# Multi-scale patch embedding, attention block and top-2 mixture-of-experts layer

A Trainium2 kernel in raw Bass, and a series of changes to it. Each change is traced through the code, then its result is given.

The kernel embeds patches at three scales, runs one attention block with layer norms for each of `B` images, and then sends every token through two of `NE` experts. Each of the four compute engines calls `over_images`, a software pipeline in which step `i` prepares tokens for image `i + 1`, runs attention for image `i` and closes image `i - 1`. The tensor engine writes scores into `S`, transposed scores into `ST`, and all other per-image products into the single banks `M0` and `M1`, which the scalar and vector engines empty. Named semaphores order the engines: a compute producer raises its own by one per call and a DMA by 16, consumers wait for a count computed from the image number, and `wait_prev` guards buffer reuse. After the last image the `moe_` functions process `NTILE` tiles of expert rows with double-buffered weights and add the results into `acc_rows`.

## The inputs

The reference program's inputs, by name, type and shape:

~~~text
x: float32 [16, 3, 64, 64]
L0_tok_W0: float32 [64, 48]
L0_tok_b0: float32 [64]
L0_tok_W1: float32 [64, 192]
L0_tok_b1: float32 [64]
L0_tok_W2: float32 [64, 768]
L0_tok_b2: float32 [64]
L0_tok_Wf: float32 [192, 192]
L0_tok_bf: float32 [192]
L0_tok_idx0: int32 [4096]
L0_tok_idx1: int32 [1024]
L0_tok_idx2: int32 [256]
L0_attn_w_qkv: float32 [192, 576]
L0_attn_w_out: float32 [192, 192]
L0_attn_b_out: float32 [192]
L0_attn_ln_g: float32 [192]
L0_attn_ln_b: float32 [192]
L0_ffn_Wr: float32 [16, 192]
L0_ffn_W1: float32 [16, 192, 768]
L0_ffn_b1: float32 [16, 768]
L0_ffn_W2: float32 [16, 768, 192]
L0_ffn_b2: float32 [16, 192]
~~~

## The kernel

This version passes the check below. Parts that the changes do not touch are left out, as marked.

~~~python
import concourse.bass as bass
from concourse import mybir
from contextlib import ExitStack
def vit_tower(nc, x0, x1, x2, w0t, w1t, w2t, b012, wft, bf, idx0, idx1, idx2, w_qkv, w_out, b_out, ln_g, ln_b,
              wrt, ew1, eb1, ew2, eb2, c_ident, c_tri, c_interp1, c_interp2, c_kone, c_iota, out):
    fp32, i32 = mybir.dt.float32, mybir.dt.int32
    ALU, ACT, AX = mybir.AluOpType, mybir.ActivationFunctionType, mybir.AxisListType
    ds = bass.ds
    P = 128
    B, T, E = out.shape
    TT = T // P
    NT = B * TT
    GP = 16
    C0, C1, C2 = (a.shape[1] // B for a in (x0, x1, x2))
    T1, T2 = idx1.shape[0] // GP, idx2.shape[0] // GP
    EM = w0t.shape[1]
    KH = E // 2
    HD, HEADS = 16, E // 16
    U, HU = 4, HEADS // 4
    G = HEADS // 4
    NX1, NX2 = GP * C1 // KH, GP * C2 // KH
    NE, DM, FF = ew1.shape
    FC = FF // P
    TOPK = 2
    NTILE = TOPK * NT + NE - 1
    ROW = E + 2
    ID, GATE = E, E + 1
    EPS = 1e-5
    SCALE = 1.0 / HD ** 0.5
    HILO = 512 // P
    xs_d = nc.dram_tensor("slot_rows", (NTILE * P, ROW), fp32).ap()
    acc_d = nc.dram_tensor("acc_rows", (NT * P + P, E), fp32).ap()
    ctx = ExitStack()
    with ctx:
        def sb(name, shape, dt=fp32):
            return ctx.enter_context(nc.sbuf_tensor(name, shape, dt))
        def ps(name, shape):
            return ctx.enter_context(nc.psum_tensor(name, shape, fp32))
        def sem(name):
            return ctx.enter_context(nc.semaphore(name))
        ident = sb("ident", [P, P])
        tri = sb("tri", [P, P])
        ones = sb("ones", [P, P])
        kone = sb("kone", [P, 1])
        mhalf = sb("mhalf", [P, TT])
        epsc = sb("epsc", [P, TT])
        m1c = sb("m1c", [T1, T])
        m2c = sb("m2c", [T2, T])
        w0s = sb("w0s", [GP * C0, EM])
        w1s = sb("w1s", [KH, NX1, EM])
        w2s = sb("w2s", [KH, NX2, EM])
        bias01 = sb("bias01", [P, 1])
        bias2 = sb("bias2", [EM, 1])
        wfa = sb("wfa", [P, E])
        wfb = sb("wfb", [EM + 1, E])
        wq = sb("wq", [KH, 2, G * P])
        wk = sb("wk", [KH, 2, G * P])
        wv = sb("wv", [KH, 2, E])
        wo = sb("wo", [KH, 2, E])
        wr = sb("wr", [KH, 2, NE])
        bout_b = sb("bout_b", [P, E])
        lng_b = sb("lng_b", [P, E])
        lnb_b = sb("lnb_b", [P, E])
        i0 = sb("i0", [P, TT, GP], i32)
        i1 = sb("i1", [T1, GP], i32)
        i2 = sb("i2", [T2, GP], i32)
        n_shared = GP * B * (C2 + C1 + TT * C0)
        shared = sb("shared", [P, n_shared])
        def carve():
            at = [0]
            def part(shape, dt=fp32):
                n = 1
                for d in shape[1:]:
                    n *= d
                a = shared[0:shape[0], at[0]:at[0] + n]
                at[0] += n
                assert at[0] <= n_shared
                if dt != fp32:
                    a = a.bitcast(dt)
                names = "abcd"[:len(shape) - 1]
# ... lines 81 to 125 left out
        var3 = sb("var3", [P, TT])
        xrow = sb("xrow", [P, NT, ROW])
        x2T = sb("x2T", [KH, 2 * T])
        lg = sb("lg", [P, NT, NE])
        x2c = sb("x2c", [P, TT, E])
        padrow = sb("padrow", [P, ROW])
        late = carve()
        iota = sb("iota", [P, NTILE])
        r_mx = late([P, NT])
        r_ls = late([P, NT, NE])
        r_p = late([P, NT, NE])
        r_sum = late([P, NT])
        r_gate = [late([P, NT]) for k in range(2)]
        r_eq = late([P, NT, NE])
        r_key = late([P, NT, NE])
        r_km = late([P, NT])
        r_hot = [late([P, NT, NE]) for k in range(2)]
        r_cnt = late([P, NT, NE])
        r_ta = [late([P, NT, NE]) for k in range(2)]
        r_sl = late([P, NT, NE])
        r_ci = late([P, NE], i32)
        r_ti = late([P, NE], i32)
        r_tn = late([P, NE])
        r_te = [late([P, NE]) for k in range(2)]
        r_base = late([P, NE])
        r_slf = late([P, NT])
        slot = [late([P, NT], i32) for k in range(2)]
        r_tt = late([P, NTILE, NE])
        r_tf = late([P, NTILE])
        tab = late([P, NTILE], i32)
        w1b = [late([KH + 1, 2, FF]) for p in range(2)]
        w2b = [late([P, FC, E]) for p in range(2)]
        b2b = [late([P, E]) for p in range(2)]
        xt = [late([P, E]) for p in range(2)]
        meta = [late([P, ROW - E]) for p in range(2)]
        xtT = [late([KH + 1, 2, P]) for p in range(2)]
        hT = [late([P, FF]) for p in range(2)]
        ysum = [late([P, E]) for p in range(2)]
        yg8 = [late([P, E]) for p in range(2)]
        BK = ps("BK", [P, 8, 512])
        S, ST, M0, M1 = BK[:, 0:HU, :], BK[:, HU:2 * HU, :], BK[:, 6, :], BK[:, 7, :]
        H = [BK[:, 2 * p:2 * p + 2, :].rearrange("p b n -> p (b n)")[:, 0:FF] for p in range(2)]
        XT = [BK[:, 4 + p, :] for p in range(2)]
        Y = [BK[:, 6 + p, 0:E] for p in range(2)]
        names = ("ld_const ld_idx0 ld_idx1 ld_idx2 ga0 ga1 ga2 ld_w dve_init pool_init pool_zero ld_pad pool_xs "
                 "pe_xT pe_o12 pe_y pe_h pe_x1T pe_q01 pe_q2k0 pe_k12 pe_v pe_s pe_nmT pe_st pe_pv "
                 "pe_oT pe_onT pe_yat pe_x2T pe_lg act_xT act_o12 act_y act_x1T act_q01 act_q2k0 act_exp "
                 "act_oT act_onT act_x2T dve_max dve_qa dve_on dve_rden dve_h dve_st1 dve_mv1 dve_x1 dve_k12 dve_v "
                 "dve_yb dve_st2 dve_mv2 dve_yn dve_st3 dve_mv3 dve_x2 dve_lg pool_rs1 pool_rs2 pool_rs3 "
                 "pool_var1 pool_var2 pool_var3 pool_ln pool_h2 pool_r st_acc "
                 "r_dve r_ls r_exp r_cnt pe_rank pe_tot r_slot r_gate1 r_gate2 r_tab sc1 sc2 "
                 "m_x0 m_x1 m_wa0 m_wa1 m_wb0 m_wb1 m_b0 m_b1 m_tr m_xT m_s1 m_gelu m_s2 m_y m_yg m_add m_meta0 m_meta1 out_done").split()
        s = {n: sem(n) for n in names}
        n_const = 20 * 16
        block = ctx.enter_context(nc.Block())
        def over_images(eng, step):
            step(-1, 1, True, False, False)
            step(0, 0, True, True, False)
            with eng.Fori(0, (B - 2) // 2) as k:
                step(2 * k + 1, 1, True, True, True)
                step(2 * k + 2, 0, True, True, True)
            step(B - 1, (B - 1) % 2, False, True, True)
            step(B, B % 2, False, False, True)
        def apart(eng):
            eng.wait_ge(s["ld_const"], n_const)
        def wait_prev(eng, which, count):
            if not (isinstance(count, int) and count <= 0):
                eng.wait_ge(which, count)
        def moe_loads(sp):
            sp.wait_ge(s["r_tab"], 1)
            sp.wait_ge(s["sc2"], 16 * NT)
            sp.wait_ge(s["sc1"], 16 * NT)
            def load(t, k, p):
                e = sp.value_load(tab[0:1, ds(t, 1)], min_val=0, max_val=NE - 1)
                wait_prev(sp, s["m_tr"], t - 1)
                sp.dma_start(xt[p][:, :], xs_d[ds(t * P, P), 0:E]).then_inc(s[f"m_x{p}"], 16)
                wait_prev(sp, s["m_s1"], t - 1)
                sp.dma_start(w1b[p][0:KH, :, :], ew1[ds(e, 1), :, :].rearrange("a (c p) f -> p (a c) f", p=KH)) \
                    .then_inc(s[f"m_wa{p}"], 16)
                sp.dma_start(w1b[p][KH:KH + 1, 1, :], eb1[ds(e, 1), :]).then_inc(s[f"m_wa{p}"], 16)
                wait_prev(sp, s["m_s2"], t - 1)
                sp.dma_start(w2b[p][:, :, :], ew2[ds(e, 1), :, :].rearrange("a (c p) d -> p (a c) d", p=P)) \
                    .then_inc(s[f"m_wb{p}"], 16)
                wait_prev(sp, s["m_y"], t - 1)
                sp.dma_start(b2b[p][:, :], eb2[ds(e, 1), :].rearrange("a d -> (a d)").partition_broadcast(P)) \
                    .then_inc(s[f"m_b{p}"], 16)
            load(0, 0, 0)
            load(1, 0, 1)
            with sp.Fori(1, NTILE // 2) as k:
                load(2 * k, k, 0)
                load(2 * k + 1, k, 1)
            load(NTILE - 1, NTILE // 2, 0)
            sp.wait_ge(s["m_add"], 16 * NTILE)
            sp.dma_start(out.rearrange("b t e -> (b t) e"), acc_d[0:NT * P, :]).then_inc(s["out_done"], 16)
            sp.wait_ge(s["out_done"], 16)
        def moe_tensor(pe):
            pe.wait_ge(s["r_cnt"], 1)
            f = r_cnt[:, :, :].rearrange("p t e -> p (t e)")
            nc.tensor.matmul(M0, tri[:, :], f, start=True, stop=True).then_inc(s["pe_rank"], 1)
            nc.tensor.matmul(M1, ones[:, :], f, start=True, stop=True).then_inc(s["pe_tot"], 1)
            def rows_T(t, k, p):
                pe.wait_ge(s[f"m_x{p}"], 16 * k + 16)
                wait_prev(pe, s["m_xT"], t - 1)
                for c in range(2):
                    last = nc.tensor.matmul(XT[p][0:KH, c * P:(c + 1) * P], xt[p][:, c * KH:(c + 1) * KH],
                                            ident[:, :], start=True, stop=True, is_transpose=True)
                last.then_inc(s["m_tr"], 1)
            def up(t, k, p):
                pe.wait_ge(s["m_xT"], t + 1)
                pe.wait_ge(s[f"m_wa{p}"], 32 * k + 32)
                wait_prev(pe, s["m_gelu"], t - 1)
                for c in range(FC):
                    o = H[p][:, c * P:(c + 1) * P]
                    nc.tensor.matmul(o, w1b[p][0:KH, 0, c * P:(c + 1) * P], xtT[p][0:KH, 0, :], start=True, stop=False)
                    last = nc.tensor.matmul(o, w1b[p][:, 1, c * P:(c + 1) * P], xtT[p][:, 1, :],
                                            start=False, stop=True)
                last.then_inc(s["m_s1"], 1)
            def down(t, k, p):
# ... lines 244 to 258 left out
            down(1, 0, 1)
            with pe.Fori(1, (NTILE - 3) // 2) as k:
                up(2 * k + 1, k, 1)
                rows_T(2 * k + 2, k + 1, 0)
# ... lines 263 to 273 left out
        def moe_scalar(act):
            act.wait_ge(s["r_ls"], 1)
            nc.scalar.activation(r_p[:, :, :], r_ls[:, :, :], ACT.Exp).then_inc(s["r_exp"], 1)
            def gelu(t, k, p):
                act.wait_ge(s["m_s1"], t + 1)
                wait_prev(act, s["m_s2"], t - 1)
                nc.scalar.activation(hT[p][:, :], H[p], ACT.Gelu).then_inc(s["m_gelu"], 1)
            gelu(0, 0, 0)
            gelu(1, 0, 1)
            with act.Fori(1, NTILE // 2) as k:
                gelu(2 * k, k, 0)
                gelu(2 * k + 1, k, 1)
            gelu(NTILE - 1, NTILE // 2, 0)
        def moe_vector(dve):
            done = [0]
            def then(ins):
                done[0] += 1
                ins.then_inc(s["r_dve"], 1)
                dve.wait_ge(s["r_dve"], done[0])
            def over_e(a):
                return a.unsqueeze(2).to_broadcast([P, NT, NE])
            V = nc.vector
# ... lines 296 to 350 left out
            def rows_T(t, k, p):
                dve.wait_ge(s["m_tr"], t + 1)
                wait_prev(dve, s["m_s1"], t - 1)
                V.tensor_copy(xtT[p][0:KH, :, :], XT[p][0:KH, 0:2 * P].rearrange("p (c t) -> p c t", c=2)) \
                    .then_inc(s["m_xT"], 1)
            def biased(t, k, p):
                dve.wait_ge(s["m_s2"], t + 1)
                dve.wait_ge(s[f"m_b{p}"], 16 * k + 16)
                wait_prev(dve, s["m_yg"], t - 1)
                V.tensor_tensor(ysum[p][:, :], Y[p], b2b[p][:, :], ALU.add).then_inc(s["m_y"], 1)
# ... lines 361 to 365 left out
            biased(1, 0, 1)
            with dve.Fori(1, (NTILE - 3) // 2) as k:
                rows_T(2 * k + 2, k + 1, 0)
                biased(2 * k, k, 0)
# ... lines 370 to 376 left out
        def moe_gpsimd(pool):
# ... lines 378 to 389 left out
            def load_meta(t, p):
                pool.dma_start(meta[p][:, :], xs_d[ds(t * P, P), E:ROW]).then_inc(s[f"m_meta{p}"], 16)
            def add(t, k, p, more=True):
                pool.wait_ge(s["m_y"], t + 1)
                pool.wait_ge(s[f"m_meta{p}"], 16 * k + 16)
# ... lines 395 to 397 left out
                if more:
                    load_meta(t + 1, 1 - p)
                apart(pool)
                pool.wait_ge(s["m_yg"], t + 1)
                nc.gpsimd.indirect_dma_start(acc_d, bass.IndirectOffsetOnAxis(meta[p][:, 0:1].bitcast(i32), 0),
                                             yg8[p][:, :], None, compute_op=ALU.add).then_inc(s["m_add"], 16)
            pool.wait_ge(s["sc2"], 16 * NT)
            pool.wait_ge(s["sc1"], 16 * NT)
            load_meta(0, 0)
            add(0, 0, 0)
            add(1, 0, 1)
            with pool.Fori(1, NTILE // 2) as k:
                add(2 * k, k, 0)
                add(2 * k + 1, k, 1)
            add(NTILE - 1, NTILE // 2, 0, more=False)
        @block.sync
        def _(sp):
            sp.dma_start(i0[:, :, :], idx0.rearrange("(c p g) -> p c g", c=TT, g=GP)).then_inc(s["ld_idx0"], 16)
            sp.dma_start(i2[:, :], idx2.rearrange("(p g) -> p g", g=GP)).then_inc(s["ld_idx2"], 16)
            sp.dma_start(i1[:, :], idx1.rearrange("(p g) -> p g", g=GP)).then_inc(s["ld_idx1"], 16)
            consts = [
                (ident[:, :], c_ident), (tri[:, :], c_tri), (kone[:, :], c_kone), (m1c[:, :], c_interp1),
                (m2c[:, :], c_interp2), (iota[:, :], c_iota), (w0s[:, :], w0t),
                (w1s[:, :, :], w1t.rearrange("(c p) e -> p c e", p=KH)),
                (w2s[:, :, :], w2t.rearrange("(c p) e -> p c e", p=KH)),
                (bias01[:, :], b012[0:P, :]), (bias2[:, :], b012[P:P + EM, :]),
                (wfa[:, :], wft[0:P, :]), (wfb[0:EM, :], wft[P:E, :]), (wfb[EM:EM + 1, :], bf),
                (wv[:, :, :], w_qkv[:, 2 * E:3 * E].rearrange("(c p) n -> p c n", p=KH)),
                (wo[:, :, :], w_out.rearrange("(c p) n -> p c n", p=KH)),
                (wr[:, :, :], wrt.rearrange("(c p) n -> p c n", p=KH)),
                (bout_b[:, :], b_out.partition_broadcast(P)), (lng_b[:, :], ln_g.partition_broadcast(P)),
                (lnb_b[:, :], ln_b.partition_broadcast(P)),
            ]
            for dst, src in consts:
                sp.dma_start(dst, src).then_inc(s["ld_const"], 16)
            sp.wait_ge(s["dve_init"], 1)
            for dst, at in ((wq, 0), (wk, E)):
                for c in range(2):
                    sp.dma_start(dst[:, c, :].rearrange("p (h d) -> p h d", d=32)[:, :, 0:HD],
                                 w_qkv[c * KH:(c + 1) * KH, at:at + E].rearrange("p (h d) -> p h d", d=HD)) \
                        .then_inc(s["ld_w"], 16)
            sp.wait_ge(s["pool_init"], 3)
            sp.dma_start(xs_d.rearrange("(t p) n -> p t n", p=P),
                         padrow[:, :].unsqueeze(1).to_broadcast([P, NTILE, ROW])).then_inc(s["ld_pad"], 16)
            sp.dma_start(acc_d[NT * P:NT * P + P, :], padrow[:, 0:E]).then_inc(s["ld_pad"], 16)
            with sp.Fori(0, B) as j:
                sp.wait_ge(s["pool_r"], j + 1)
                sp.dma_start(acc_d[ds(j * T, T), :].rearrange("(t p) e -> p t e", p=P),
                             hr[:, ds(TT * j, TT), :]).then_inc(s["st_acc"], 16)
            moe_loads(sp)
        @block.tensor
        def _(pe):
            pe.wait_ge(s["ld_const"], n_const)
            pe.wait_ge(s["ld_w"], 64)
            pe.wait_ge(s["dve_init"], 2)
            def transpose(dst, src, n):
                return nc.tensor.matmul(dst, src, ident[0:n, 0:n], start=True, stop=True, is_transpose=True)
            def f_xT(n):
                for c in range(TT):
                    transpose(M0[0:GP * C0, c * P:(c + 1) * P], xs0[:, c, :, :].rearrange("p g c -> p (g c)"), P)
                f = xs1[:, :, :].rearrange("p g c -> p (g c)")
                for c in range(NX1):
                    transpose(M0[0:KH, T + c * T1:T + (c + 1) * T1], f[:, c * KH:(c + 1) * KH], T1)
                f = xs2[:, :, :].rearrange("p g c -> p (g c)")
                at = T + NX1 * T1
                for c in range(NX2):
                    last = transpose(M0[0:KH, at + c * T2:at + (c + 1) * T2], f[:, c * KH:(c + 1) * KH], T2)
                last.then_inc(s["pe_xT"], 1)
            def f_o12(n):
                pe.wait_ge(s["act_xT"], n + 1)
                for c in range(NX1):
                    nc.tensor.matmul(M0[0:T1, 0:EM], x12T[:, c * T1:(c + 1) * T1], w1s[:, c, :],
                                     start=(c == 0), stop=(c == NX1 - 1))
                at = NX1 * T1
                for c in range(NX2):
                    last = nc.tensor.matmul(M0[0:T2, EM:2 * EM], x12T[:, at + c * T2:at + (c + 1) * T2],
                                            w2s[:, c, :], start=(c == 0), stop=(c == NX2 - 1))
                last.then_inc(s["pe_o12"], 1)
            def f_y(n):
                apart(pe)
                pe.wait_ge(s["act_o12"], n + 1)
                nc.tensor.matmul(M0[0:EM, 0:T], w0s[:, :], x0T[:, :], start=True, stop=True)
                nc.tensor.matmul(M0[EM:2 * EM, 0:T], o12[:, 0:EM], m1c[:, :], start=True, stop=True)
                nc.tensor.matmul(M0[0:EM, T:2 * T], o12[0:T2, EM:2 * EM], m2c[:, :], start=True, stop=True) \
                    .then_inc(s["pe_y"], 1)
            def f_h(n):
                pe.wait_ge(s["act_y"], n + 1)
                for c in range(TT):
                    o = M0[:, c * E:(c + 1) * E]
                    nc.tensor.matmul(o, y01[:, c * P:(c + 1) * P], wfa[:, :], start=True, stop=False)
                    last = nc.tensor.matmul(o, y2[:, c * P:(c + 1) * P], wfb[:, :], start=False, stop=True)
                last.then_inc(s["pe_h"], 1)
            def f_x1T(n):
                pe.wait_ge(s["dve_x1"], n + 1)
                for c in range(2):
                    for t in range(TT):
                        last = transpose(M0[0:KH, (c * TT + t) * P:(c * TT + t + 1) * P],
                                         xn1[:, t, c * KH:(c + 1) * KH], P)
                last.then_inc(s["pe_x1T"], 1)
            def project(dst, w, g):
                for c in range(2):
                    last = nc.tensor.matmul(dst, w[:, c, g * P:(g + 1) * P], x1T[:, c, :],
                                            start=(c == 0), stop=(c == 1))
                return last
            def f_q01(n):
                pe.wait_ge(s["act_x1T"], n + 1)
                project(M0[:, 0:T], wq, 0)
                project(M0[:, T:2 * T], wq, 1).then_inc(s["pe_q01"], 1)
            def f_q2k0(n):
                pe.wait_ge(s["act_q01"], n + 1)
                project(M0[:, 0:T], wq, 2)
                project(M0[:, T:2 * T], wk, 0).then_inc(s["pe_q2k0"], 1)
            def f_k12(n):
                pe.wait_ge(s["act_q2k0"], n + 1)
                project(M0[:, 0:T], wk, 1)
                project(M0[:, T:2 * T], wk, 2).then_inc(s["pe_k12"], 1)
# ... lines 514 to 520 left out
            def a_s(i, p, u):
# ... lines 522 to 525 left out
                for t in range(TT):
                    for a in range(HU):
                        g, r = divmod(HU * u + a, 4)
                        rows = slice(32 * r, 32 * r + 32)
                        last = nc.tensor.matmul(S[:, a, t * T:(t + 1) * T], qT[p][rows, g, t * P:(t + 1) * P],
                                                kT[p][rows, g, :], start=True, stop=True)
                last.then_inc(s["pe_s"], 1)
            def a_nmT(i, g):
                pe.wait_ge(s["dve_max"], U * i + g + 2)
                for t in range(TT):
                    last = transpose(M1[:, t * P:(t + 1) * P],
                                     negmax[:, t, 4 * g:4 * g + 4, :].rearrange("p h d -> p (h d)"), P)
                last.then_inc(s["pe_nmT"], 1)
            def a_st(i, p, u):
                pe.wait_ge(s["dve_qa"], G * i + min(u + 1, G))
                wait_prev(pe, s["act_exp"], U * i + u)
                for t in range(TT):
                    for a in range(HU):
                        g, r = divmod(HU * u + a, 4)
                        rows = slice(32 * r, 32 * r + 32)
                        last = nc.tensor.matmul(ST[:, a, t * T:(t + 1) * T], kT[p][rows, g, t * P:(t + 1) * P],
                                                qa[rows, g, :], start=True, stop=True)
                last.then_inc(s["pe_st"], 1)
            def a_pv(i, p, u):
# ... lines 550 to 558 left out
            def b_oT(j, t):
                if t == 0:
                    pe.wait_ge(s["act_oT"], U * j + U)
                else:
                    pe.wait_ge(s["dve_on"], TT * j + t)
                for u in range(U):
                    last = transpose(M1[:, u * HU * 32:(u + 1) * HU * 32], oT[:, u, t * P:(t + 1) * P], HU * 32)
                last.then_inc(s["pe_oT"], 1)
            def b_onT(j):
                pe.wait_ge(s["dve_on"], TT * j + TT)
                for c in range(2):
                    for t in range(TT):
                        f = on[:, t, :, :].rearrange("p h d -> p (h d)")
                        last = transpose(M1[0:KH, (c * TT + t) * P:(c * TT + t + 1) * P],
                                         f[:, c * KH:(c + 1) * KH], P)
                last.then_inc(s["pe_onT"], 1)
            def b_y(j):
                pe.wait_ge(s["act_onT"], j + 1)
                for t in range(TT):
                    for c in range(2):
                        last = nc.tensor.matmul(M1[:, t * E:(t + 1) * E],
                                                onT[:, (c * TT + t) * P:(c * TT + t + 1) * P], wo[:, c, :],
                                                start=(c == 0), stop=(c == 1))
                last.then_inc(s["pe_yat"], 1)
            def b_x2T(j):
                pe.wait_ge(s["dve_x2"], j + 1)
                for c in range(2):
                    for t in range(TT):
                        last = transpose(M1[0:KH, (c * TT + t) * P:(c * TT + t + 1) * P],
                                         x2c[:, t, c * KH:(c + 1) * KH], P)
                last.then_inc(s["pe_x2T"], 1)
            def b_lg(j):
                pe.wait_ge(s["act_x2T"], j + 1)
                for t in range(TT):
                    for c in range(2):
                        last = nc.tensor.matmul(M1[:, t * NE:(t + 1) * NE],
                                                x2T[:, (c * TT + t) * P:(c * TT + t + 1) * P], wr[:, c, :],
                                                start=(c == 0), stop=(c == 1))
                last.then_inc(s["pe_lg"], 1)
            def step(i, p, tok, att, clo):
                n, j = i + 1, i - 1
                if att:
                    a_s(i, p, 0)
                if clo:
                    b_oT(j, 0)
                if att:
                    a_s(i, p, 1)
                if clo:
                    b_oT(j, 1)
                if att:
                    if clo:
                        pe.wait_ge(s["dve_on"], TT * j + TT)
                    if tok:
                        pe.wait_ge(s["dve_v"], n)
                        pe.wait_ge(s["pool_xs"], n + 1)
                    a_nmT(i, 0)
                if tok:
                    if not att:
                        pe.wait_ge(s["pool_xs"], n + 1)
                    f_xT(n)
                if att:
                    a_st(i, p, 0)
                    a_s(i, p, 2)
                if tok:
                    f_o12(n)
                if clo:
                    if att:
                        pe.wait_ge(s["dve_qa"], G * i + 1)
                    b_onT(j)
                if att:
                    pe.wait_ge(s["act_onT"], j + 1) if clo else pe.wait_ge(s["dve_qa"], G * i + 1)
                    a_nmT(i, 1)
                    a_st(i, p, 1)
                if tok:
                    f_y(n)
                if att:
                    pe.wait_ge(s["dve_qa"], G * i + 2)
                    a_pv(i, p, 0)
                    a_s(i, p, 3)
                if clo:
                    if att:
                        pe.wait_ge(s["act_oT"], U * i + 1)
                    b_y(j)
                if tok:
                    f_h(n)
                if att:
                    pe.wait_ge(s["dve_yb"], j + 1) if clo else pe.wait_ge(s["act_oT"], U * i + 1)
                    a_nmT(i, 2)
                    a_st(i, p, 2)
                    pe.wait_ge(s["dve_qa"], G * i + 3)
                    a_pv(i, p, 1)
                    a_st(i, p, 3)
                if tok:
                    f_x1T(n)
                if att:
                    pe.wait_ge(s["act_oT"], U * i + 2)
                    a_pv(i, p, 2)
                if tok:
                    f_q01(n)
                    f_q2k0(n)
                if att:
                    pe.wait_ge(s["act_oT"], U * i + 3)
                    a_pv(i, p, 3)
                if tok:
                    f_k12(n)
                if clo:
                    pe.wait_ge(s["act_oT"], U * i + 4) if att else pe.wait_ge(s["dve_yb"], j + 1)
                    b_x2T(j)
                    b_lg(j)
                if tok:
                    f_v(n)
                if clo and att:
                    pe.wait_ge(s["dve_lg"], j + 1)
            over_images(pe, step)
            moe_tensor(pe)
        @block.scalar
        def _(act):
            act.wait_ge(s["ld_const"], n_const)
            def f_xT(n):
                act.wait_ge(s["pe_xT"], n + 1)
                wait_prev(act, s["pe_y"], n)
                nc.scalar.activation(x0T[:, :], M0[0:GP * C0, 0:T], ACT.Copy)
                nc.scalar.activation(x12T[:, :], M0[0:KH, T:2 * T], ACT.Copy).then_inc(s["act_xT"], 1)
            def f_o12(n):
                act.wait_ge(s["pe_o12"], n + 1)
                nc.scalar.activation(o12[:, 0:EM], M0[0:T1, 0:EM], ACT.Copy)
                nc.scalar.activation(o12[0:T2, EM:2 * EM], M0[0:T2, EM:2 * EM], ACT.Copy) \
                    .then_inc(s["act_o12"], 1)
            def f_y(n):
                act.wait_ge(s["pe_y"], n + 1)
                wait_prev(act, s["pe_h"], n)
                nc.scalar.activation(y01[:, :], M0[:, 0:T], ACT.Identity, bias=bias01[:, :])
                nc.scalar.activation(y2[0:EM, :], M0[0:EM, T:2 * T], ACT.Identity, bias=bias2[:, :]) \
                    .then_inc(s["act_y"], 1)
            def f_x1T(n):
                act.wait_ge(s["pe_x1T"], n + 1)
                wait_prev(act, s["pe_v"], n)
                nc.scalar.activation(x1T[:, :, :].rearrange("p c t -> p (c t)"), M0[0:KH, :], ACT.Copy) \
                    .then_inc(s["act_x1T"], 1)
# ... lines 698 to 704 left out
            def f_q2k0(n, p):
                act.wait_ge(s["pe_q2k0"], n + 1)
                nc.scalar.activation(qT[p][:, 2, :], M0[:, 0:T], ACT.Copy, scale=SCALE)
                nc.scalar.activation(kT[p][:, 0, :], M0[:, T:2 * T], ACT.Identity, bias=kone[:, :]) \
                    .then_inc(s["act_q2k0"], 1)
            def a_exp(i, u):
                act.wait_ge(s["pe_st"], U * i + u + 1)
                wait_prev(act, s["pe_pv"], U * i + u - 1)
                nc.scalar.activation(pT[u % 2][:, :, :], ST[:, :, :], ACT.Exp).then_inc(s["act_exp"], 1)
            def a_oT(i, u):
                act.wait_ge(s["pe_pv"], U * i + u + 1)
                if u == 0:
                    wait_prev(act, s["pe_oT"], TT * i)
                nc.scalar.activation(oT[:, u, :], M1[0:HU * 32, 0:T], ACT.Copy).then_inc(s["act_oT"], 1)
            def b_onT(j):
                act.wait_ge(s["pe_onT"], j + 1)
                wait_prev(act, s["pe_yat"], j)
                nc.scalar.activation(onT[:, :], M1[0:KH, :], ACT.Copy).then_inc(s["act_onT"], 1)
            def b_x2T(j):
                act.wait_ge(s["pe_x2T"], j + 1)
                wait_prev(act, s["pe_lg"], j)
                nc.scalar.activation(x2T[:, :], M1[0:KH, :], ACT.Copy).then_inc(s["act_x2T"], 1)
            def step(i, p, tok, att, clo):
                n, j = i + 1, i - 1
                if tok:
                    f_xT(n)
                if att:
                    a_exp(i, 0)
                if tok:
                    f_o12(n)
                if clo:
                    b_onT(j)
                if att:
                    a_exp(i, 1)
                if tok:
                    f_y(n)
                if att:
                    a_oT(i, 0)
                    a_exp(i, 2)
                    a_oT(i, 1)
                    a_exp(i, 3)
                if tok:
                    f_x1T(n)
                if att:
                    a_oT(i, 2)
                if tok:
                    f_q01(n, 1 - p)
                    f_q2k0(n, 1 - p)
                if att:
                    a_oT(i, 3)
                if clo:
                    b_x2T(j)
            over_images(act, step)
            moe_scalar(act)
        @block.vector
        def _(dve):
# ... lines 761 to 769 left out
            def norm_stats(src, st, mv, done_st, done_mv, n):
                for t in range(TT):
                    last = nc.vector.bn_stats(st[:, t, :], src(t))
                last.then_inc(done_st, 1)
                apart(dve)
                dve.wait_ge(done_st, n + 1)
                for t in range(TT):
                    last = nc.vector.bn_aggr(mv[:, t, :], st[:, t, :])
                last.then_inc(done_mv, 1)
            def normalize(dst, src, mv, rs):
                for t in range(TT):
                    last = nc.vector.tensor_scalar(dst(t), src(t), mv[:, t, 0:1], rs[:, t:t + 1],
                                                   ALU.subtract, ALU.mult)
                return last
            def f_h(n):
                dve.wait_ge(s["pe_h"], n + 1)
                dst = hr[:, ds(TT * n, TT), :]
                nc.vector.tensor_copy(dst, M0[:, 0:TT * E].rearrange("p (t e) -> p t e", e=E)) \
                    .then_inc(s["dve_h"], 1)
                apart(dve)
                dve.wait_ge(s["dve_h"], n + 1)
                wait_prev(dve, s["pool_rs1"], n)
                norm_stats(lambda t: hr[:, ds(TT * n + t, 1), :].rearrange("p a e -> p (a e)"),
                           st1, mv1, s["dve_st1"], s["dve_mv1"], n)
            def f_x1(n):
                dve.wait_ge(s["pool_rs1"], n + 1)
                wait_prev(dve, s["pe_x1T"], n)
                normalize(lambda t: xn1[:, t, :], lambda t: hr[:, ds(TT * n + t, 1), :].rearrange("p a e -> p (a e)"),
                          mv1, rs1).then_inc(s["dve_x1"], 1)
            def f_k12(n, p):
                dve.wait_ge(s["pe_k12"], n + 1)
                wait_prev(dve, s["pe_st"], U * (n - 1))
                nc.vector.tensor_scalar(kT[p][:, 1:3, :].rearrange("p g t -> p (g t)"), M0[:, :], kone[:, :],
                                        None, ALU.add).then_inc(s["dve_k12"], 1)
            def f_v(n, p):
                dve.wait_ge(s["pe_v"], n + 1)
                wait_prev(dve, s["pe_pv"], U * (n - 1))
                nc.vector.tensor_copy(v[p][:, :, :, 0:HD],
                                      M0[:, 0:TT * E].rearrange("p (t h d) -> p t h d", t=TT, d=HD)) \
                    .then_inc(s["dve_v"], 1)
            def a_max(i, u):
# ... lines 811 to 813 left out
                nc.vector.tensor_reduce(negmax[:, :, HU * u:HU * u + HU, HD].rearrange("p t h -> p h t"),
                                        S[:, :, :].rearrange("p a (t k) -> p a t k", t=TT), AX.X, ALU.max,
                                        negate=True).then_inc(s["dve_max"], 1)
            def a_qa(i, p, g):
                dve.wait_ge(s["pe_nmT"], G * i + g + 1)
                if g == 0:
                    wait_prev(dve, s["pe_st"], U * i)
                nc.vector.tensor_tensor(qa[:, g, :], M1[:, 0:T], qT[p][:, g, :], ALU.add) \
                    .then_inc(s["dve_qa"], 1)
# ... lines 823 to 832 left out
            def b_yb(j):
                dve.wait_ge(s["pe_yat"], j + 1)
                nc.vector.tensor_tensor(yb[:, :, :], M1[:, 0:TT * E].rearrange("p (t e) -> p t e", e=E),
                                        bout_b[:, :].unsqueeze(1).to_broadcast([P, TT, E]), ALU.add) \
                    .then_inc(s["dve_yb"], 1)
                apart(dve)
                dve.wait_ge(s["dve_yb"], j + 1)
                norm_stats(lambda t: yb[:, t, :], st2, mv2, s["dve_st2"], s["dve_mv2"], j)
            def b_yn(j):
                dve.wait_ge(s["pool_rs2"], j + 1)
                wait_prev(dve, s["pool_h2"], j)
                normalize(lambda t: yn[:, t, :], lambda t: yb[:, t, :], mv2, rs2).then_inc(s["dve_yn"], 1)
            def b_stats(j):
                apart(dve)
                dve.wait_ge(s["pool_h2"], j + 1)
                wait_prev(dve, s["pool_rs3"], j)
                norm_stats(lambda t: hr[:, ds(TT * j + t, 1), :].rearrange("p a e -> p (a e)"),
                           st3, mv3, s["dve_st3"], s["dve_mv3"], j)
            def b_x2(j):
                dve.wait_ge(s["pool_rs3"], j + 1)
                wait_prev(dve, s["pool_r"], j)
                wait_prev(dve, s["pe_x2T"], j)
                normalize(lambda t: x2c[:, t, :], lambda t: hr[:, ds(TT * j + t, 1), :].rearrange("p a e -> p (a e)"),
                          mv3, rs3).then_inc(s["dve_x2"], 1)
            def b_lg(j):
                dve.wait_ge(s["pe_lg"], j + 1)
                nc.vector.tensor_copy(lg[:, ds(TT * j, TT), :], M1[:, 0:TT * NE].rearrange("p (t e) -> p t e", e=NE)) \
                    .then_inc(s["dve_lg"], 1)
            def step(i, p, tok, att, clo):
                n, j = i + 1, i - 1
                if att:
                    a_max(i, 0)
                if clo:
                    b_on(j, 0)
                if att:
                    a_max(i, 1)
                if clo:
                    b_on(j, 1)
                if att:
                    a_qa(i, p, 0)
                    a_max(i, 2)
                    a_qa(i, p, 1)
                    a_max(i, 3)
                if clo:
                    b_yb(j)
                if tok:
                    f_h(n)
                if att:
                    a_qa(i, p, 2)
                if clo:
                    b_yn(j)
                if tok:
                    f_x1(n)
                if clo:
                    b_stats(j)
                if tok:
                    f_k12(n, 1 - p)
                if clo:
                    b_x2(j)
                    b_lg(j)
                if tok:
                    f_v(n, 1 - p)
            over_images(dve, step)
            moe_vector(dve)
        @block.gpsimd
        def _(pool):
# ... lines 899 to 922 left out
            def f_xs(n):
# ... lines 924 to 926 left out
                nc.gpsimd.tensor_copy(xs0[:, :, :, :].rearrange("p t g c -> p (t g) c"),
                                      g0[:, :, :, ds(n * C0, C0)].rearrange("p t g c -> p (t g) c")) \
                    .then_inc(s["pool_xs"], 1)
            def rsqrt(rs, mv, var, ready, free, added, done, n):
                pool.wait_ge(ready, n + 1)
                wait_prev(pool, free, n)
                nc.gpsimd.tensor_tensor(var[:, :], mv[:, :, 1], epsc[:, :], ALU.add).then_inc(added, 1)
                pool.wait_ge(added, n + 1)
                nc.gpsimd.tensor_tensor(rs[:, :], var[:, :], mhalf[:, :], ALU.pow).then_inc(done, 1)
            def step(i, p, tok, att, clo):
                n, j = i + 1, i - 1
                if tok:
                    f_xs(n)
                if clo:
                    rsqrt(rs2, mv2, var2, s["dve_mv2"], s["dve_yn"], s["pool_var2"], s["pool_rs2"], j)
                if tok:
                    rsqrt(rs1, mv1, var1, s["dve_mv1"], s["dve_x1"], s["pool_var1"], s["pool_rs1"], n)
                if clo:
                    hj = hr[:, ds(TT * j, TT), :]
                    pool.wait_ge(s["dve_yn"], j + 1)
                    nc.gpsimd.tensor_tensor(yg[:, :, :], yn[:, :, :], lng_b[:, :].unsqueeze(1).to_broadcast([P, TT, E]),
                                            ALU.mult).then_inc(s["pool_ln"], 1)
                    pool.wait_ge(s["pool_ln"], 2 * j + 1)
                    nc.gpsimd.tensor_tensor(yl[:, :, :], yg[:, :, :], lnb_b[:, :].unsqueeze(1).to_broadcast([P, TT, E]),
                                            ALU.add).then_inc(s["pool_ln"], 1)
                    pool.wait_ge(s["pool_ln"], 2 * j + 2)
                    nc.gpsimd.tensor_tensor(hj, hj, yl[:, :, :], ALU.add).then_inc(s["pool_h2"], 1)
                    pool.wait_ge(s["pool_h2"], j + 1)
                    rsqrt(rs3, mv3, var3, s["dve_mv3"], s["dve_x2"], s["pool_var3"], s["pool_rs3"], j)
                    pool.wait_ge(s["dve_x2"], j + 1)
                    nc.gpsimd.tensor_copy(xrow[:, ds(TT * j, TT), 0:E], x2c[:, :, :])
                    nc.gpsimd.tensor_tensor(hj, hj, x2c[:, :, :], ALU.add).then_inc(s["pool_r"], 1)
            over_images(pool, step)
            moe_gpsimd(pool)
def _interpolation(n_in, n_out):
    import numpy as np
    pos = (np.arange(n_out, dtype=np.float32) + np.float32(0.5)) * np.float32(n_in / n_out) - np.float32(0.5)
    pos = np.clip(pos, 0.0, n_in - 1).astype(np.float32)
# ... lines 965 to 971 left out
def kernel(**inputs):
    import numpy as np
    import concourse.bacc as bacc
    from concourse import mybir
    from concourse.bass_utils import run_bass_kernel_spmd
    a = {k: np.asarray(v) for k, v in inputs.items()}
    x = a["x"]
    B, C, H, _ = x.shape
    T, P = 256, 128
    def patches(p):
        h = H // p
        t = x.reshape(B, C, h, p, h, p).transpose(2, 4, 0, 3, 5, 1)
        return t.reshape(h * h, B * p * p * C)
    k = "L0_tok_"
    arrays = {
# ... lines 987 to 998 left out
        "c_iota": np.tile(np.arange(2 * B * T // P + 15, dtype=np.float32), (P, 1)),
# ... lines 1000 to 1002 left out
    args = [nc.dram_tensor(n, v.shape, mybir.dt.from_np(v.dtype), kind="ExternalInput").ap()
            for n, v in arrays.items()]
    args.append(nc.dram_tensor("out", (B, T, 192), mybir.dt.float32, kind="ExternalOutput").ap())
# ... lines 1006 to 1009 left out
~~~

## The check

Each version is built for the chip and then run in the instruction-level simulator with its race detector on. The run must end, and the outputs must be finite and agree with the reference within bounds. A version can fail by a data race (a PSUM bank conflict among them), a semaphore race, a deadlock, NaN or inf, wrong values, a read of memory that it has not written, or a refusal by the build. The simulator fills memory that was never written with NaN and refuses most reads of bytes that still belong to an earlier tile.

## Change 1, to the kernel above

~~~diff
--- before.py
+++ after.py
@@ -453,6 +453,8 @@
             def transpose(dst, src, n):
                 return nc.tensor.matmul(dst, src, ident[0:n, 0:n], start=True, stop=True, is_transpose=True)
             def f_xT(n):
+                apart(pe)
+                pe.wait_ge(s["pool_xs"], n + 1)
                 for c in range(TT):
                     transpose(M0[0:GP * C0, c * P:(c + 1) * P], xs0[:, c, :, :].rearrange("p g c -> p (g c)"), P)
                 f = xs1[:, :, :].rearrange("p g c -> p (g c)")
@@ -610,11 +612,8 @@
                         pe.wait_ge(s["dve_on"], TT * j + TT)
                     if tok:
                         pe.wait_ge(s["dve_v"], n)
-                        pe.wait_ge(s["pool_xs"], n + 1)
                     a_nmT(i, 0)
                 if tok:
-                    if not att:
-                        pe.wait_ge(s["pool_xs"], n + 1)
                     f_xT(n)
                 if att:
                     a_st(i, p, 0)
~~~

The tensor engine's wait for `pool_xs` at `n + 1` moves from two places in `step` into the start of `f_xT`, behind an `apart(pe)` call. Two things are to be checked: whether every `f_xT` transpose reads `xs0`, `xs1` and `xs2` only after Pool's copies for image `n`, and whether `a_nmT(i, 0)` has all its operands and `M1` ordered by waits other than `pool_xs`.

On Pool the copy into `xs0` ends with `.then_inc(s["pool_xs"], 1)`, and `f_xs(n)` is called once in each step with `tok`, so count `n + 1` belongs to image `n`. On the tensor engine `f_xT` is called at one place, under `if tok:`, and its body now opens with `apart(pe)` and `pe.wait_ge(s["pool_xs"], n + 1)`. The transposes of `xs0`, `xs1` and `xs2` all follow that wait in the queue, in `step(-1, ...)` as well as in the steps with `att`. `apart(pe)` asks for `ld_const` at 320, which the engine's first line already waited for. The reads stay behind Pool's signal.

`a_nmT(i, 0)` reads `negmax` and `ident` and writes `M1`. Its own wait, `dve_max` at `4 * i + 2`, covers two `a_max` calls, heads 0 to 5, and group 0 uses heads 0 to 3. With `clo`, `dve_on` at `TT * j + TT` frees `M1` from `b_oT`; at `i = 0` no closing work has used it. None of these operands comes from `f_xs`, and `dve_v` at `n` still precedes `f_xT`, so `M0` is free too.

Verdict: it passes the check.

Result: the version passed the check.

## Change 2, to the kernel above

~~~diff
--- before.py
+++ after.py
@@ -181,7 +181,9 @@
         def over_images(eng, step):
             step(-1, 1, True, False, False)
             step(0, 0, True, True, False)
-            with eng.Fori(0, (B - 2) // 2) as k:
+            step(1, 1, True, True, True)
+            step(2, 0, True, True, True)
+            with eng.Fori(1, (B - 2) // 2) as k:
                 step(2 * k + 1, 1, True, True, True)
                 step(2 * k + 2, 0, True, True, True)
             step(B - 1, (B - 1) % 2, False, True, True)
~~~

The first iteration of the `Fori` in `over_images` is written out as `step(1, ...)` and `step(2, ...)`, and the loop starts from 1. Two things are to be checked: whether each engine still runs every step from -1 to `B` exactly once and in order, and whether the waits in the written-out steps, where `wait_prev` drops constant counts of zero or less, still order every buffer reuse.

`iota` has `NTILE = TOPK * NT + NE - 1` columns and `c_iota` has `2 * B * T // P + 15`, so `NE` is 16. The matmul of `r_cnt` into the 512 columns of `M0` needs `NT * NE` = 512, so `NT` is 32 and `B` is 16. The loop bound is 7: k = 0 to 6 gave steps 1 to 14. Now steps 1 and 2 are written out with the same parities and flags, and k = 1 to 6 gives 3 to 14, followed by `step(B - 1, ...)` and `step(B, ...)`. All four engines call the same `over_images`, so each runs -1 to 16 once, in order.

In `step(1, ...)`, `n` is 2 and `j` is 0. The dropped waits are those counted by `j`, such as `pe_yat`, `pe_lg`, `pool_h2` and `dve_yn`. A semaphore always satisfies a count of 0, and image 0 is the first to fill `onT`, `x2T` and `yn`. Waits counted by `n` or `i` remain: `f_k12` rewrites `kT[0]` after `pe_st` reaches `U * (n - 1)` = 4. In step 2, `j` is 1 and every such wait is emitted.

Verdict: it passes the check.

Result: the version passed the check.

## Change 3, on top of change 1

~~~diff
--- before.py
+++ after.py
@@ -453,8 +453,6 @@
             def transpose(dst, src, n):
                 return nc.tensor.matmul(dst, src, ident[0:n, 0:n], start=True, stop=True, is_transpose=True)
             def f_xT(n):
-                apart(pe)
-                pe.wait_ge(s["pool_xs"], n + 1)
                 for c in range(TT):
                     transpose(M0[0:GP * C0, c * P:(c + 1) * P], xs0[:, c, :, :].rearrange("p g c -> p (g c)"), P)
                 f = xs1[:, :, :].rearrange("p g c -> p (g c)")
~~~

The `apart(pe)` call and the wait for `pool_xs` at `n + 1` are removed from the start of `f_xT`. Two things are to be checked: whether each `f_xT` read of `xs0`, `xs1` and `xs2` is ordered after Pool's copies for image `n`, and whether `M0` is released by its last reader, through `dve_v`, before the `f_xT` transposes write it.

Pool fills `xs0` in `f_xs(n)` and signals with `.then_inc(s["pool_xs"], 1)`. The tensor engine starts with three waits, on `ld_const`, `ld_w` and `dve_init`, then enters `step(-1, 1, True, False, False)`. There `att` and `clo` are false, so the first thing issued is `f_xT(0)`, whose body now begins with the transposes. Constants, weights and vector-engine initialisation say nothing about Pool's copy for image 0, so no wait stands between that copy and these reads.

`M0` is in order. With `att`, `pe.wait_ge(s["dve_v"], n)` shows that the vector engine's `f_v(n - 1)` has read it; in step -1 it has no earlier reader.

The break is therefore in `xs0`. The transposes read it before Pool's copy has written it, and the simulator holds NaN there. Both column blocks, 0 to 127 and 128 to 255, carry NaN into `M0[0:GP * C0, 0:T]`. `pe_xT` rises to 1, and the scalar engine's copy from that part of `BK` into `x0T` reads NaN throughout. On a chip the same reads would take stale bytes.

Verdict: it produces NaN or inf.

Result: the version produced NaN or inf.

~~~text
NonfiniteError: BK has 12288 nan elements, 100%
~~~
